# A change to a kernel

A Trainium2 kernel in raw Bass. Each change is traced through the code before it is run; then its result is given, and at the end why.

## The inputs

From the reference program:

~~~python
kernel_name = 'mk_gnn_preln_d2_gnn_r32_9a9099'
~~~

The reference program's inputs, by name, type and shape:

~~~text
x: float32 [50000, 128]
src: int32 [100000]
dst: int32 [100000]
edge_attr_64: float32 [1650000, 64]
L0_gnn_Wl1: float32 [128, 128]
L0_gnn_bl1: float32 [128]
L0_gnn_Wr1: float32 [128, 128]
L0_gnn_Wlh: float32 [2, 128, 128]
L0_gnn_blh: float32 [2, 128]
L0_gnn_Wrh: float32 [2, 128, 128]
L1_gnn_W: float32 [128, 128]
L1_gnn_att_src: float32 [128]
L1_gnn_att_dst: float32 [128]
L1_gnn_bias: float32 [128]
L1_gnn_We: float32 [64, 128]
L1_gnn_be: float32 [128]
~~~

## The kernel

This version passes the check below. Parts that the changes do not touch are left out, as marked.

~~~python
import concourse.bass as bass
from concourse import mybir
from contextlib import ExitStack
F32 = mybir.dt.float32
BF16 = mybir.dt.bfloat16
I32 = mybir.dt.int32
ALU = mybir.AluOpType
ACT = mybir.ActivationFunctionType
AX = mybir.AxisListType
P = 128
N = 50000
E = 100000
D = 128
TILE = 2 * P
NG = -(-N // TILE)
NPAD = NG * TILE
TAIL = N - (NG - 1) * TILE
BEYOND = 1 << 20
NW = 3
SG = 4
NSG = NG // SG
# ... lines 22 to 28 left out
RUN = 5 * P
# ... lines 30 to 37 left out
HALF = NG // 2
UNROLL = 12
WRING = UNROLL // SG * SW
MRING = 2 * SW
RING = 4
DEEP = 12
GRING = UNROLL // SG
NRING = 6
OWN = 7
NT = -(-N // P)
NE = -(-E // P)
TAIL_T = N - (NT - 1) * P
NAT_P, NAT = 125, 800
CW = 132
FAR = float(1 << 18)
NOWHERE = -1000.0
# ... lines 54 to 60 stand in the diff
        if i is not None and off < 0:
            i, off = i - 1, off + UNROLL
        self.i, self.off = i, off
        self.t = off if i is None else UNROLL * i + off
        self.b = off % 2
        self.r = off % RING
# ... lines 67 to 70 left out
        self.there = i is not None or 0 <= off < NG
# ... lines 72 to 76 left out
        self.win = [(own + n) % WRING for n in range(NW)]
        self.mw = [(own + n) % MRING for n in range(NW)]
        self.new = range(0 if self.m == 0 else 1, NW)
        self.parts = range(0 if self.k == 0 else 1, NW)
    def at(self, d):
        return Step(self.i, self.off + d)
    def uses(self, ring):
        return self.off // ring if self.i is None else (UNROLL // ring) * self.i + self.off // ring
def steps(eng, late, body):
    for t in range(NG + late):
        body(Step(None, t))
# ... lines 88 to 102 left out
def wait(eng, sem, value):
    if not isinstance(value, int) or value > 0:
        eng.wait_ge(sem, value)
# ... lines 106 to 110 left out
    def inc(self, instruction, by=1):
# ... lines 112 to 115 left out
    def at(self, n):
        return self.i * self.per + (self.base + n)
# ... lines 118 to 120 left out
def build(nc, x, src, dst, wl1, bl1, wr1, wlh, blh, wrh, w_gat, att_s, att_d, bias, out):
    ctx = ExitStack()
    with ctx:
        def sb(name, shape, dt=F32):
            return ctx.enter_context(nc.sbuf_tensor(name, shape, dt))
        def sem(name):
            return ctx.enter_context(nc.semaphore(name))
        tab = [nc.dram_tensor(f"tab{i}", [NPAD, D], F32).ap() for i in range(2)]
        turned = [nc.dram_tensor(f"turned{i}", [NG * P, TILE], F32).ap() for i in range(2)]
        inv_d = nc.dram_tensor("inv_d", [NG, TILE], F32).ap()
# ... lines 131 to 134 left out
        tab_c = nc.dram_tensor("tab_c", [NPAD, CW], F32).ap()
        x1_d = nc.dram_tensor("x1_d", [NPAD, D], F32).ap()
        ident = sb("ident", [P, P])
# ... lines 138 to 142 left out
        part = sb("part", [P, 2])
        thr = sb("thr", [P, 2])
        eps = sb("eps", [P, 1])
        w_raw = sb("w_raw", [P, 7, P])
        wcat = sb("wcat", [P, LAYERS, 2 * D])
        w_t = sb("w_t", [P, P])
        wg = sb("wg", [P, D + 2])
# ... lines 150 to 161 stand in the diff
        cmp_n = sb("cmp_n", [NAT_P, NAT])
        cmp_m = sb("cmp_m", [NAT_P, NAT])
        first = sb("first", [NAT_P, P])
# ... lines 165 to 177 left out
        in_tile = cut_w[0:HALF, 0:2 * RUN].rearrange("p (q e) -> p q e", q=2)
# ... lines 179 to 182 left out
        deg = sb("deg", [HALF, 2, TILE])
# ... lines 184 to 194 left out
        after = sb("after", [HALF, HWIN, P])
# ... lines 196 to 215 left out
        rows = sb("rows", [P, WRING, CW])
        sage = sb("sage", [P, 8960])
        x_g = sage[:, 0:7168].rearrange("p (r e) -> p r e", r=GR)
        own_t = sage[:, 0:1792].rearrange("p (v e) -> p v e", v=OWN)
        inv_b = sage[:, 1792:2816].rearrange("p (r e) -> p r e", r=RING)
# ... lines 221 to 226 stand in the diff
        h_c = sage[:, 5888:6400].rearrange("p (b j d) -> p b j d", b=2, j=2)
        h_t = sage[:, 6400:6912].rearrange("p (b e) -> p b e", b=2)
        g_c = sage[:, 6912:7968].rearrange("p (r j c) -> p r j c", r=RING, j=2)
        xin = sb("xin", [P, RING, 2, D])
# ... lines 231 to 236 stand in the diff
        own_c = own_w[:, :].rearrange("p (r j c) -> p r j c", r=DEEP, j=2)
        cut = cut_w[:, :].bitcast(BF16).rearrange("p (w n) -> p w n", w=WRING)
        prob = sage[:, 0:4608].rearrange("p (w n) -> p w n", w=MRING)
        node_of = sage[:, 4608:6144].bitcast(BF16).rearrange("p (r e) -> p r e", r=NRING)
        x1c = sage[:, 6144:7680].rearrange("p (r j d) -> p r j d", r=NRING, j=2)
        res = sage[:, 7680:8704].rearrange("p (r j d) -> p r j d", r=RING, j=2)
        part_o = sage[:, 8704:8960].rearrange("p (j d) -> p j d", j=2)
# ... lines 244 to 278 left out
        g_h = spare[:, 1556:1684]
        g_t = spare[:, 1684:1940]
        g_st = sb("g_st", [P, 6])
# ... lines 282 to 311 stand in the diff
            eng.wait_ge(row_ld[g.q], 16 * ((ph - 1) * gathered(g.q, NG) + gathered(g.q, g.t + 1)))
        def own_there(eng, g, ph):
            if ph == 1:
                eng.wait_ge(S["oc_a"], g.t + 1)
            else:
                eng.wait_ge(S[f"ol{g.v}"], 16 * ((ph - 2) * (NG // OWN) + g.uses(OWN) + 1))
        block = ctx.enter_context(nc.Block())
        def pair_rows(a, t):
# ... lines 320 to 325 stand in the diff
            eng.dma_start(d_nat[:, :], dst.rearrange("(p a) -> p a", a=NAT)).then_inc(S["nat_ld"], 16)
            eng.wait_ge(S["const_v"], 1)
            eng.dma_start(d_nxt[0:NAT_P - 1, :],
# ... lines 329 to 337 left out
            for a, to in zip((src, dst), edges):
                eng.dma_start(to[0:E].rearrange("(p a) -> p a", a=NAT), a.rearrange("(p a) -> p a", a=NAT)
                              ).then_inc(S["edge_st"], 16)
            for to in edges:
                eng.dma_start(to[E:EP].rearrange("(p a) -> p a", p=2), pad[:, :]).then_inc(S["edge_st"], 16)
# ... lines 343 to 357 left out
            for n, b in enumerate([bl1, blh[0, :], blh[1, :], bias]):
                eng.dma_start(b_bc[:, n, :], b.partition_broadcast(P)).then_inc(wt, 16)
# ... lines 360 to 363 left out
            for g in range(NSG):
                eng.wait_ge(S["h_a"], g + 1)
# ... lines 366 to 376 left out
            with eng.Else():
                general_sync(eng)
        def fast_sync(eng):
# ... lines 380 to 389 stand in the diff
                for v in range(OWN):
# ... lines 391 to 402 stand in the diff
                            wait(eng, S["ot_done"], g.t - RING + 1)
# ... lines 404 to 426 stand in the diff
                eng.wait_ge(S[f"stx{b}"], 16 * (NG // 2))
            def phase_c(s):
                for g in ahead(s, 4):
                    if g.there:
                        wait(eng, S["res_v"], g.t - DEEP + 1)
                        eng.dma_start(own_c[:, g.q, :, :], node_rows(tab_c, g.t)).then_inc(S[f"cl{g.q}"], 16)
# ... lines 433 to 439 stand in the diff
                    if o.last:
                        eng.dma_start(out[N - TAIL:N, :], res[0:TAIL, o.r, 0, :]).then_inc(S[f"out{o.r}"], 16)
                    else:
                        eng.dma_start(node_rows(out, o.t), res[:, o.r, :, :]).then_inc(S[f"out{o.r}"], 16)
            steps(eng, 8, phase_c)
            for r in range(RING):
                eng.wait_ge(S[f"out{r}"], 16 * NG // RING)
        def gpsimd_program(eng):
            g = S["const_g"]
            eng.memset(ident[:, :], 0.0).then_inc(g, 1)
# ... lines 450 to 454 left out
            eng.memset(shift_m[:, :, :], 0.0).then_inc(S["shift_g"], 1)
            eng.wait_ge(S["shift_g"], 1)
            for k in range(1, GROUP_ROWS):
                eng.affine_select(out=shift_m[:, k - 1, :], in_=shift_m[:, k - 1, :], compare_op=ALU.not_equal,
                                  fill=1.0, base=k, pattern=[[-1, HALF]], channel_multiplier=1).then_inc(S["shift_g"], 1)
            eng.memset(rows[:, :, :], 0.0).then_inc(S["zrow"], 1)
            eng.memset(low[:, :], 0.0).then_inc(S["low_g"], 1)
            eng.memset(g_row[:, :], 0.0).then_inc(S["low_g"], 1)
            eng.memset(g_dst[:, :], 0.0).then_inc(S["low_g"], 1)
            eng.memset(g_sum[:, :], 0.0).then_inc(S["low_g"], 1)
            eng.memset(g_new[:, :], 0.0).then_inc(S["low_g"], 1)
            eng.memset(g_node[:, :], 0.0).then_inc(S["low_g"], 1)
            eng.memset(g_x[:, :], 0.0).then_inc(S["low_g"], 1)
            eng.memset(g_init[:, :, :], 0.0).then_inc(S["low_g"], 1)
            eng.wait_ge(S["low_g"], 8)
            eng.affine_select(out=low[:, :], in_=low[:, :], compare_op=ALU.is_ge, fill=1.0,
                              base=0, pattern=[[1, P]], channel_multiplier=-1).then_inc(S["low_g"], 1)
            eng.memset(g_init[:, 1, D + 1:D + 2], -BIG).then_inc(S["low_g"], 1)
            eng.memset(g_node[:, D:D + 1], 1.0).then_inc(S["low_g"], 1)
# ... lines 474 to 493 left out
            to = [head[:, k, :] for k in range(4)] + [tail[:, 0, :], tail[:, 1, :], head[:, 4, :]]
# ... lines 495 to 504 left out
        def fast_gpsimd(eng):
            eng.wait_ge(S["zrow"], 1)
            eng.wait_ge(S["idx_g"], 1)
            for ph in range(1, LAYERS + 2):
                ka = (ph - 1) * NG
# ... lines 510 to 533 left out
        def scalar_program(eng):
            def weights():
                for n in range(7):
                    eng.wait_ge(S["wt_ps"], n + 1)
                    to = wcat[:, n // 2, (n % 2) * D:(n % 2 + 1) * D] if n < 6 else w_t[:, :]
                    eng.activation(to, bank[n][:, 0:P], ACT.Copy).then_inc(S["wt_cp"], 1)
                eng.activation(wg[:, 0:D], w_raw[:, 6, :], ACT.Copy).then_inc(S["wt_cp"], 1)
                eng.wait_ge(S["wt_ps"], 8)
                eng.activation(wg[:, D:D + 2], bank[0][:, 0:2], ACT.Copy).then_inc(S["wg_cp"], 1)
            for g in range(NSG + 1):
                if g == GAHEAD:
                    weights()
                if g < NSG:
                    eng.wait_ge(S["ln_v"], g + 1)
                    eng.activation(std[:, g % 2, :], mv[:, g % 2, :, 1], ACT.Sqrt, bias=eps[:, 0:1]
                                   ).then_inc(S["ln_a"], 1)
                o = g - 1
                if o >= 0:
                    eng.wait_ge(S["nmr_v"], o + 1)
# ... lines 553 to 555 left out
                    a.then_inc(S["h_a"], 1)
# ... lines 557 to 562 left out
        def fast_scalar(eng):
            def norm_scale(g, k):
                eng.wait_ge(S["ln_v"], k + 1)
                eng.activation(std[:, g.b, 0:2], mv[:, g.b, 0:2, 1], ACT.Sqrt, bias=eps[:, 0:1]
                               ).then_inc(S["ln_a"], 1)
            def norm(g, k, to, tile, at):
                eng.wait_ge(S["nmr_v"], k + 1)
                for j in range(2):
# ... lines 571 to 582 stand in the diff
                    for o in ahead(s, 2):
                        if ph == 1 and o.there:
                            eng.wait_ge(S["ot_done"], o.t + 1)
                            wait(eng, S["dense_done"], o.t - OWN + 1)
                            eng.activation(own_t[:, o.v, :].rearrange("p (n j) -> p j n", j=2),
                                           pair(ps_own[o.b], D, D), ACT.Copy).then_inc(S["oc_a"], 1)
                    o = s.at(-4)
# ... lines 590 to 641 stand in the diff
                    rows_there(eng, s, LAYERS + 1)
                    wait(eng, S["zm_done"], s.t - SG - 2)
                    for w in s.new:
                        a, b = columns(s, w)
                        m = eng.activation(score[:, s.mw[w], a:b], cut[:, s.win[w], a:b], ACT.Identity,
                                           bias=rows[:, s.win[w], D:D + 1])
                    m.then_inc(S["sc_a"], 1)
                o = s.at(-1)
                if o.there:
                    eng.wait_ge(S["mx_v"], o.t + 1)
                    wait(eng, S["br_done"], o.uses(SG) - 1)
                    eng.activation(node_of[:, o.n, :], ps_z[o.t % 3][:, :], ACT.Identity, scale=1.0 / CUT,
                                   bias=ones[:, 0:1]).then_inc(S["mt_a"], 1)
                    if s.k == 0:
                        eng.wait_ge(S["fs_v"], 10 * o.uses(SG) + 5)
                        eng.activation(pself[:, :], dself[:, :], ACT.Exp).then_inc(S["pf_a"], 1)
                o = s.at(-7)
                if o.there:
                    eng.wait_ge(S["hs_v"], 4 * o.uses(SG) + 4)
# ... lines 661 to 669 left out
        def tensor_program(eng):
            eng.wait_ge(S["const_g"], 4)
            eng.wait_ge(S["prep_ld"], 1)
            eng.transpose(bank[7][:, 0:NAT_P], first[:, :], ident[0:NAT_P, 0:NAT_P]).then_inc(S["first_ps"], 1)
# ... lines 674 to 696 left out
        def fast_tensor(eng):
            eng.wait_ge(S["wg_cp"], 1)
            eng.wait_ge(S["idx_g"], 2)
            def sums(s, ph):
                eng.wait_ge(S["mask_done"], (ph - 1) * NG + s.t + 1)
                wait(eng, S["sum_v"], kept(ph, s.t, len(ps_agg[ph])))
                rows_there(eng, s, ph)
                to = ps_agg[ph][s.t % len(ps_agg[ph])]
                for w, a, b in ((1, 0, TILE), (0, 0, P), (2, P, TILE)):
                    c = a if w == 1 else P - a
                    m = eng.matmul(to[:, a:b], rows[:, s.win[w], 0:D], mask[:, s.mw[w], c:c + b - a],
                                   start=(w == 1), stop=(w == 2))
                m.then_inc(S["agg_done"], 1)
            for ph in range(1, LAYERS):
                ka = (ph - 1) * NG
                def phase(s):
                    for o in ahead(s, 3):
                        if ph == 1 and o.there:
                            eng.wait_ge(S[f"x_ld{o.r}"], 16 * (o.uses(RING) + 1))
                            wait(eng, S["oc_a"], o.t - 1)
                            for j in range(2):
                                m = eng.transpose(ps_own[o.b][:, j * P:(j + 1) * P], xin[:, o.r, j, :], ident[:, :])
                            m.then_inc(S["ot_done"], 1)
# ... lines 720 to 722 left out
                    if o.there:
                        own_there(eng, o, ph)
                        eng.wait_ge(S["t_v"], ka + o.t + 1)
                        wait(eng, S["z_a"], kept(ph, o.t, len(ps_zz[ph])))
                        to = ps_zz[ph][o.t % len(ps_zz[ph])][:, 0:TILE]
                        eng.matmul(to, wcat[:, ph - 1, D:2 * D], own_t[:, o.v, :], start=True, stop=False)
                        eng.matmul(to, wcat[:, ph - 1, 0:D], agg_t[:, o.r, :], start=False, stop=True
                                   ).then_inc(S["dense_done"], 1)
# ... lines 731 to 778 stand in the diff
                    for j in range(2):
# ... lines 780 to 788 stand in the diff
                if s.there:
                    eng.wait_ge(S["sc_a"], s.t + 1)
                    wait(eng, S["mt_a"], s.t - 2)
                    for j in range(2):
                        for n in range(2):
                            m = eng.transpose(ps_z[s.t % 3][:, j * TILE + n * P:j * TILE + (n + 1) * P],
                                              score[:, s.mw[j + n], (1 - n) * P:(2 - n) * P], ident[:, :])
# ... lines 796 to 807 left out
                if o.there and s.k == 0:
                    eng.wait_ge(S["mt_a"], o.t + 1)
                    eng.wait_ge(S["fs_v"], 10 * o.uses(SG) + 10)
                    wait(eng, S["hs_v"], 4 * o.uses(SG))
# ... lines 812 to 820 left out
            steps(eng, 8, phase_c)
        def vector_program(eng):
            eng.memset(pad[:, :], BEYOND)
            eng.memset(d_nxt[:, :], N).then_inc(S["const_v"], 1)
# ... lines 825 to 831 stand in the diff
                seq[0] += 1
                ins.then_inc(S["prep_seq"], 1)
                eng.wait_ge(S["prep_seq"], seq[0])
            op(eng.tensor_copy(part[:, :], part_i[:, :]))
            op(eng.tensor_scalar(thr[:, 0:1], part[:, 0:1], 2.0 * TILE, None, ALU.mult))
            op(eng.tensor_scalar(thr[:, 1:2], part[:, 0:1], 2.0 * TILE, float(TILE), ALU.mult, ALU.add))
            eng.wait_ge(S["nat_ld"], 16)
            op(eng.tensor_scalar(first[:, :], ones[0:NAT_P, :], d_nat[:, 0:1], None, ALU.mult))
            eng.sem_inc(S["prep_ld"], 1)
# ... lines 841 to 859 left out
            eng.sem_inc(S["prep_v"], 1)
            def stats_g(g):
                eng.wait_ge(S[f"xg{g % GR}"], 16 * (g // GR + 1))
                wait(eng, S["ln_v"], g)
# ... lines 864 to 918 left out
            eng.sem_inc(S["chain_v"], 1)
# ... lines 920 to 926 left out
            for k in (2, 1):
                to = came[:, 0:1] if k > 1 else lead[:, 0:1]
# ... lines 929 to 1002 left out
        def fast_vector(eng, op, close_up):
            eng.wait_ge(S["low_g"], 11)
            def stats(g, k, tile, at):
                wait(eng, S["ln_v"], k)
# ... lines 1007 to 1009 left out
            def stats_end(g, k):
                eng.wait_ge(S["bn_v"], k + 1)
                if g.i is not None:
                    eng.sem_inc(S["turn_v"], 1)
                for j in range(2):
                    m = eng.bn_aggr(mv[:, g.b, j, :], bst[:, j, :])
                m.then_inc(S["ln_v"], 1)
            def scale(g, k):
                eng.wait_ge(S["ln_a"], k + 1)
                wait(eng, S["h_a"], k - 1)
                eng.reciprocal(rstd[:, g.b, 0:2], std[:, g.b, 0:2]).then_inc(S["rs_v"], 1)
            def shift(g, k):
                eng.wait_ge(S["rs_v"], k + 1)
                eng.scalar_tensor_tensor(nmr[:, g.b, 0:2], mv[:, g.b, 0:2, 0], -1.0, rstd[:, g.b, 0:2], ALU.mult,
                                         ALU.mult).then_inc(S["nmr_v"], 1)
            op(eng.tensor_tensor(in_tile[:, :, :], in_tile[:, :, :], valid[:, :, :], ALU.subtract))
            op(eng.tensor_tensor(w_a[:, :, :], iota[0:HALF, :].unsqueeze(1).to_broadcast([HALF, 2, RUN]),
                                 drel[:, :, :], ALU.subtract))
            op(eng.tensor_tensor(ends[:, :, :], w_a[:, :, :], in_tile[:, :, :], ALU.mult))
            for b in range(MOVES_S):
                close_up(ends, b)
# ... lines 1031 to 1037 stand in the diff
                    return
                a, b = columns(g, w)
                node = dcol[:, bass.ds(g.w + w, 1)]
                if value is None:
                    m = eng.tensor_scalar(to[:, g.mw[w], a:b], io[:, a:b], node, None, ALU.is_equal)
                else:
                    m = eng.tensor_scalar(to[:, g.win[w], a:b], io[:, a:b], node, value, ALU.not_equal, ALU.mult)
                if w == NW - 1:
                    m.then_inc(S[done], 1)
            def mask_part(g, ph, w):
                if g.there:
                    if w == 0:
                        wait(eng, S["agg_done"], kept(ph, g.t, 8))
                    masks(g, mask, iota, "mask_done", w, None)
            def with_own(o, ph):
                ka = (ph - 1) * NG
                eng.wait_ge(S["agg_done"], ka + o.t + 1)
                own_there(eng, o, ph)
                wait(eng, S["dense_done"], kept(ph, o.t, RING))
                ps = ps_agg[ph][o.t % len(ps_agg[ph])]
                eng.tensor_tensor(agg_t[:, o.r, :], ps[:, 0:TILE], own_t[:, o.v, :], ALU.add).then_inc(S["sum_v"], 1)
            def mean(o, ph):
                eng.wait_ge(S["sum_v"], (ph - 1) * NG + o.t + 1)
                eng.wait_ge(S[f"il{o.r}"], 16 * ((ph - 1) * (NG // RING) + o.uses(RING) + 1))
                eng.tensor_tensor(agg_t[:, o.r, :], agg_t[:, o.r, :], inv_b[:, o.r, :], ALU.mult
# ... lines 1063 to 1068 stand in the diff
                    if s.t == 0:
                        for g in (s, s.at(1), s.at(2)):
                            for w in range(NW):
                                mask_part(g, ph, w)
                    if o.there:
                        with_own(o, ph)
                    mask_part(s.at(3), ph, 0)
                    mask_part(s.at(3), ph, 1)
                    mask_part(s.at(3), ph, 2)
                    if o.there:
                        mean(o, ph)
                    f = s.at(-5)
# ... lines 1081 to 1099 stand in the diff
                eng.wait_ge(S[f"sq{v}"], 16 * (LAYERS - 1) * (NG // OWN))
# ... lines 1101 to 1133 stand in the diff
                    eng.tensor_tensor(x1b[:, b.b, :, :], x1[:, b.r, :, :],
# ... lines 1135 to 1141 stand in the diff
                        if w == 0:
                            wait(eng, S["pr_a"], g.t - DEEP + 1)
                        masks(g, cut, iota_b, "cut_v", w, -CUT)
                if s.i is None and s.t == 0:
# ... lines 1146 to 1150 left out
                if front:
                    for n in range(SG):
                        f = s.at(n - SG)
                        eng.wait_ge(S[f"cl{f.q}"], 16 * (f.uses(DEEP) + 1))
# ... lines 1155 to 1158 left out
                    wait(eng, S["br_done"], o.uses(SG))
                    eng.wait_ge(S["mx_v"], o.t + 1)
                    eng.tensor_tensor(top[:, :], mx[:, :], oc[:, :, D], ALU.max).then_inc(fs, 1)
                    wait(eng, S["pf_a"], o.uses(SG))
# ... lines 1163 to 1259 left out
        def general_sync(eng):
            v_base = 0
            eng.wait_ge(S["low_g"], 11)
            for ph in range(LAYERS + 2):
                ld, st = Count(S[f"gn_ld{ph}"]), Count(S[f"gn_st{ph}"])
# ... lines 1265 to 1292 left out
                    eng.sem_inc(S["turn_s"], 1)
# ... lines 1294 to 1297 left out
        def general_gpsimd(eng):
            stored = {0: 32, 1: 32, 2: 32, 3: 48}
            v_base = 0
            for ph in range(LAYERS + 1):
                ld, rw, st = Count(S[f"ge_ld{ph}"]), Count(S[f"ge_rows{ph}"]), Count(S[f"ge_st{ph}"])
# ... lines 1303 to 1416 left out
        def general_vector(eng):
# ... lines 1418 to 1429 left out
            def sums(ph):
                kb = NE * (ph - 1)
                with eng.Fori(0, NE) as i:
                    ev.begin(8, i)
                    def o(ins):
                        ev.inc(ins)
                        eng.wait_ge(S["ge_v"], ev.now())
                    edge_ids(o, i, kb)
                    eng.wait_ge(S["ge_m"], i * 2 + (2 * kb + 1))
                    o(eng.tensor_scalar(same[:, :], bank[0][:, 0:P], df[:, 0:1], None, ALU.is_equal))
                    first_of(o)
                    eng.wait_ge(S["ge_m"], i * 2 + (2 * kb + 2))
                    eng.wait_ge(S[f"ge_rows{ph - 1}"], i * 32 + 32)
                    o(eng.tensor_tensor(g_new[:, 0:D + 1], g_sum[:, 0:D + 1], bank[1][:, 0:D + 1], ALU.add))
                ev.end(NE)
# ... lines 1445 to 1473 left out
            for ph in range(LAYERS + 2):
# ... lines 1475 to 1482 left out
                def body(t, n):
# ... lines 1484 to 1490 left out
                            eng.sem_inc(S["turn_v"], 1)
# ... lines 1492 to 1500 left out
                    elif ph <= LAYERS:
# ... lines 1502 to 1506 left out
                        to = g_node[:, 0:D] if ph < LAYERS else wide[:, :]
# ... lines 1508 to 1555 left out
~~~

## The check

Each version is built for the chip and then run in the instruction-level simulator with its race detector on. The run must end, and the outputs must be finite and agree with the reference within bounds. A version can fail by a data race, a semaphore race, a deadlock, NaN or inf, wrong values, a read of memory that it has not written, or a refusal by the build. The simulator fills memory that was never written with NaN and refuses most reads of bytes that still belong to an earlier tile. The race detector takes semaphore waits and drains, with what follows from them, as order. Queue order serves between TensorE's matmuls and transposes, except in the row-tile case below; on another engine it does not order a compute instruction's write after an earlier compute instruction's read, whatever the distance. It also counts as data races, when nothing orders them, two engines on one PSUM bank and 32-partition quadrant, reads included; two matmuls from different row tiles of one tiling mode into one bank and quadrant; and two Pool instructions in which different Q7 cores both read or both write the same 16 partitions, the cores being counted from each operand's start partition. A wait on an engine's compute instruction covers its earlier compute instructions. Most reads of SBUF or PSUM bytes last written under another tensor's name are refused, padding included.

## Change 1, to the kernel above

~~~diff
--- before.py
+++ after.py
@@ -54,7 +54,6 @@
 BIG = 2.0 ** 126
 CUT = 2.0 ** 100
 LAYERS = 3
-SP = 3
 EP = (E // (RUN + 1) + 2) * (RUN + 1)
 class Step:
     def __init__(self, i, off):
@@ -150,12 +149,6 @@
         att = sb("att", [P, 2])
         b_bc = sb("b_bc", [P, LAYERS + 1, D])
         b_col = sb("b_col", [P, LAYERS - 1])
-        ones_b = sb("ones_b", [P, P], BF16)
-        b_part = sb("b_part", [SP, SP, D], BF16)
-        b_rest = sb("b_rest", [SP, 2, D])
-        b_sum = sb("b_sum", [SP, D])
-        b_row = sb("b_row", [SP, 2, D], BF16)
-        is_part = sb("is_part", [SP, SP])
         d_nat = sb("d_nat", [NAT_P, NAT], I32)
         d_nxt = sb("d_nxt", [NAT_P, NAT], I32)
         s_nat = sb("s_nat", [NAT_P, NAT], I32)
@@ -221,6 +214,7 @@
         agg_t = sage[:, 2816:3840].rearrange("p (r e) -> p r e", r=RING)
         new_t = sage[:, 3840:5632].rearrange("p (v e) -> p v e", v=OWN)
         new_h = sage[:, 5632:6656].rearrange("p (r j d) -> p r j d", r=RING, j=2)
+        w_out = sage[:, 6656:8448].rearrange("p (v j d) -> p v j d", v=OWN, j=2)
         act = sage[:, 3840:4352].rearrange("p (b j d) -> p b j d", b=2, j=2)
         x1 = sage[:, 4352:5376].rearrange("p (r j d) -> p r j d", r=RING, j=2)
         x1b = sage[:, 5376:5888].rearrange("p (b j d) -> p b j d", b=2, j=2)
@@ -231,6 +225,9 @@
         mask = sb("mask", [P, MRING, TILE])
         bst = sb("bst", [P, GJ, 6])
         mv = sb("mv", [P, 2, GJ, 2])
+        t_b = sb("t_b", [P, 2, 2, D])
+        deg_n = sb("deg_n", [P, 4, HALF])
+        inv_n = sb("inv_n", [P, 4, HALF])
         std = sb("std", [P, 2, GJ])
         rstd = sb("rstd", [P, 2, GJ])
         nmr = sb("nmr", [P, 2, GJ])
@@ -282,30 +279,35 @@
         g_mv = sb("g_mv", [P, 2])
         g_out = spare[:, 1940:2068]
         bank = [ctx.enter_context(nc.psum_tensor(f"bank{i}", [P, 512], F32)) for i in range(8)]
-        ps_agg = [None, bank[0:2], bank[0:3], bank[0:2]]
-        ps_zz = [None, bank[3:5], bank[3:6], bank[3:5]]
+        ps_agg = [None, bank[0:2], bank[0:3]]
+        ps_zz = [None, bank[3:5], bank[3:5]]
         ps_own = [bank[2], bank[5]]
+        ps_deg = bank[2]
         ps_n = bank[6:8]
-        ps_g = [bank[2], bank[5]]
+        ps_p = bank[5:8]
+        ps_y = bank[0:4]
+        ps_g = bank[4:6]
         ps_z = [bank[0], bank[1], bank[3]]
         ps_e = bank[2]
         ps_o = bank[4:8]
-        def pair(bk, w=D, stride=D):
-            return bk[:, 0:2 * stride].rearrange("p (j w) -> p j w", j=2)[:, :, 0:w]
+        def pair(bk, w=D, stride=D, at=0):
+            return bk[:, 0:2 * stride].rearrange("p (j w) -> p j w", j=2)[:, :, at:at + w]
         names = ("const_g const_v prep_v prep_ld nat_ld src_ld nxt_ld wt_ld row_ld run_ld "
                  "wt_ps wt_cp first_ps idx_g ix_ps front_d net_v pk_st win_ld end_v deg_v inv_st "
                  "x_ld0 x_ld1 x_ld2 x_ld3 xg0 xg1 xg2 xg3 xg4 xg5 xg6 hg0 hg1 hg2 hg3 hg4 hg5 hg6 ol0 ol1 ol2 ol3 ol4 ol5 ol6 il0 il1 il2 il3 ot_done oc_a mask_done agg_done "
-                 "sum_v t_v l_v z_a n_cp sq0 sq1 sq2 sq3 sq4 sq5 sq6 b_v ln_v ln_a rs_v nmr_v h_a tr_done ht_cp dense_done wg_done g_cp st0 st1 st2 "
+                 "sum_v t_v l_v y_v w_v z_a dn_ps dn_v n_cp sq0 sq1 sq2 sq3 sq4 sq5 sq6 b_v ln_v ln_a rs_v nmr_v h_a tr_done ht_cp dense_done wg_done g_cp st0 st1 st2 "
                  "st3 x1_v x1b_v stx0 stx1 "
                  "one_v turn cl0 cl1 cl2 cl3 cl4 cl5 cl6 cl7 cl8 cl9 cl10 cl11 cx0 cx1 cx2 cx3 cx4 cx5 cut_v sc_a zm_done "
                  "mx_v mt_a fs_v pf_a br_done hs_v pr_a t1_v "
                  "pv_done res_v cd_v bn_v out0 out1 out2 out3 zrow flag_v flag_ps wg_cp flag_rdy "
-                 "ge_v ge_a ge_m gn_v gn_a "
-                 "gn_m low_g edge_st prep_seq turn_v turn_s chain_v chain_ps shift_g").split()
+                 "ge_v ge_a "
+                 "low_g edge_st prep_seq turn_v turn_s chain_v chain_ps shift_g").split()
         S = {n: sem(n) for n in names}
         general = [f"ge_{n}{k}" for k in range(LAYERS + 1) for n in ("ld", "rows", "st")]
         general += [f"gn_{n}{k}" for k in range(LAYERS + 2) for n in ("ld", "st")]
         main = [f"{n}{k}" for n, ring in (("ol", OWN), ("sq", OWN), ("il", RING), ("cl", RING)) for k in range(ring)]
+        general += ["ge_m", "gn_v", "gn_a", "gn_m"]
+        main += ["dn_v", "y_v", "w_v", "dn_ps"]
         S.update((n, S[of]) for n, of in zip(general, main, strict=True))
         row_ld = [sem(f"row_ld{q}") for q in range(DEEP)]
         def rows_there(eng, g, ph):
@@ -320,6 +322,9 @@
             return a[t * TILE:(t + 1) * TILE, :].rearrange("(p j) d -> p j d", j=2)
         def kept(ph, t, ring):
             return (ph - 1) * NG + max(t - ring + 1, 0)
+        def of_node(a, t):
+            u, q = t // 2, t % 2
+            return [a[:, 2 * q + j, u:u + 1] for j in range(2)]
         def node_rows(a, t):
             return a[bass.ds(t * TILE, TILE), :].rearrange("(j p) d -> p j d", j=2)
         def sync_program(eng):
@@ -380,10 +385,9 @@
             def load_x(s):
                 ld = S[f"x_ld{s.r}"]
                 if s.last:
-                    eng.dma_start(xin[0:TAIL // 2, s.r, :, :],
-                                  x[N - TAIL:N, :].rearrange("(p j) d -> p j d", j=2)).then_inc(ld, 16)
+                    eng.dma_start(xin[0:TAIL, s.r, 0, :], x[N - TAIL:N, :]).then_inc(ld, 16)
                 else:
-                    eng.dma_start(xin[:, s.r, :, :], pair_rows(x, s.t)).then_inc(ld, 16)
+                    eng.dma_start(xin[:, s.r, :, :], node_rows(x, s.t)).then_inc(ld, 16)
             for g in range(GR):
                 eng.wait_ge(S[f"hg{g}"], 16 * len(range(g, NSG, GR)))
             for ph in range(1, LAYERS + 1):
@@ -391,12 +395,16 @@
                     wait(eng, S[f"sq{v}"], 16 * (ph - 1) * (NG // OWN))
                 def load(g):
                     if ph > 1:
-                        wait(eng, S["dense_done"], kept(ph, g.t, OWN))
+                        wait(eng, S["dense_done" if ph < LAYERS else "agg_done"], kept(ph, g.t, OWN))
                         eng.dma_start(own_t[:, g.v, :], turned[(ph - 1) % 2][g.t * P:(g.t + 1) * P, :]
                                       ).then_inc(S[f"ol{g.v}"], 16)
-                    wait(eng, S["t_v"], kept(ph, g.t, RING))
-                    eng.dma_start(inv_b[:, g.r, :], inv_d[g.t, :].partition_broadcast(P)
-                                  ).then_inc(S[f"il{g.r}"], 16)
+                    if ph < LAYERS:
+                        wait(eng, S["t_v"], kept(ph, g.t, RING))
+                        eng.dma_start(inv_b[:, g.r, :], inv_d[g.t, :].partition_broadcast(P)
+                                      ).then_inc(S[f"il{g.r}"], 16)
+                    else:
+                        wait(eng, S["x1_v"], g.t - RING + 1)
+                        load_x(g)
                 def phase(s):
                     for g in ahead(s, 5):
                         if ph == 1 and g.there:
@@ -404,23 +412,19 @@
                             eng.dma_start(xin[:, g.r, :, :], pair_rows(tab[0], g.t)).then_inc(S[f"x_ld{g.r}"], 16)
                     if ph == 1 and s.t == 0:
                         eng.wait_ge(S["deg_v"], 1)
-                        eng.dma_start(inv_d[:, :].rearrange("(u q) e -> u (q e)", q=2),
-                                      deg[:, :, :].rearrange("u q e -> u (q e)")).then_inc(S["inv_st"], 16)
+                        eng.dma_start(inv_d[:, :].rearrange("(u q) e -> u q e", q=2), in_tile[:, :, 0:TILE]
+                                      ).then_inc(S["inv_st"], 16)
                         eng.wait_ge(S["inv_st"], 16)
                     for g in ahead(s, 2):
                         if g.there:
                             load(g)
-                    g = s.at(-2)
-                    if ph == LAYERS and g.there:
-                        wait(eng, S["x1_v"], g.t - RING + 1)
-                        load_x(g)
-                    o = s.at(-6)
+                    o = s.at(-4)
                     if ph == LAYERS and o.there:
                         eng.wait_ge(S["x1b_v"], o.t + 1)
                         eng.dma_start(pair_rows(x1_d, o.t), x1b[:, o.b, :, :]).then_inc(S[f"stx{o.b}"], 16)
                 if ph == LAYERS:
-                    eng.wait_ge(S["oc_a"], NG)
-                steps(eng, 6 if ph == LAYERS else 0, phase)
+                    eng.wait_ge(S["ot_done"], NG)
+                steps(eng, 4 if ph == LAYERS else 0, phase)
             for r in range(RING):
                 eng.wait_ge(S[f"st{r}"], 16 * (LAYERS * NG // RING))
             for b in range(2):
@@ -433,7 +437,7 @@
                 g = s.at(-3)
                 if g.there:
                     wait(eng, S["res_v"], g.t - NRING + 1)
-                    eng.dma_start(x1c[:, g.n, :, :], node_rows(x1_d, g.t)).then_inc(S[f"cx{g.n}"], 16)
+                    eng.dma_start(x1c[:, g.n, :, :], pair_rows(x1_d, g.t)).then_inc(S[f"cx{g.n}"], 16)
                 o = s.at(-8)
                 if o.there:
                     eng.wait_ge(S["res_v"], o.t + 1)
@@ -571,12 +575,18 @@
                     a = eng.activation(to[:, j, :], tile[:, at, j, :], ACT.Relu,
                                        bias=nmr[:, g.b, j:j + 1], scale=rstd[:, g.b, j:j + 1])
                 a.then_inc(S["h_a"], 1)
-            def store_t(o, ph, done):
-                eng.wait_ge(done, max(ph - 1, 0) * NG + o.t + 1)
-                eng.dma_start(turned[ph % 2][o.t * P:(o.t + 1) * P, :], new_t[:, o.v, :]).then_inc(S[f"sq{o.v}"], 16)
-            def store_h(o, ph, done):
-                eng.wait_ge(done, max(ph - 1, 0) * NG + o.t + 1)
-                eng.dma_start(pair_rows(tab[ph % 2], o.t), new_h[:, o.r, :, :]).then_inc(S[f"st{o.r}"], 16)
+            def store_t(o, ph):
+                if ph == 1:
+                    eng.wait_ge(S["l_v"], o.t + 1)
+                    of = new_t[:, o.v, :]
+                else:
+                    eng.wait_ge(S["w_v"], o.t + 1)
+                    of = w_out[:, o.v, :, :].rearrange("p j d -> p (j d)")
+                eng.dma_start(turned[ph % 2][o.t * P:(o.t + 1) * P, :], of).then_inc(S[f"sq{o.v}"], 16)
+            def store_h(o, ph):
+                eng.wait_ge(S["n_cp"], (ph - 1) * NG + o.t + 1)
+                to = pair_rows(tab[1], o.t) if ph == 1 else node_rows(tab[0], o.t)
+                eng.dma_start(to, new_h[:, o.r, :, :]).then_inc(S[f"st{o.r}"], 16)
             for ph in range(1, LAYERS):
                 ka = (ph - 1) * NG
                 def phase(s):
@@ -590,52 +600,60 @@
                     if o.there:
                         eng.wait_ge(S["dense_done"], ka + o.t + 1)
                         wait(eng, S["tr_done"], kept(ph, o.t, OWN))
-                        wait(eng, S[f"sq{o.v}"], 16 * ((ph - 1) * (NG // OWN) + o.uses(OWN)))
+                        if ph == 1:
+                            wait(eng, S[f"sq{o.v}"], 16 * o.uses(OWN))
+                        else:
+                            wait(eng, S[f"sq{o.v}"], 16 * (NG // OWN))
                         eng.activation(new_t[:, o.v, :], ps_zz[ph][o.t % len(ps_zz[ph])][:, 0:TILE], ACT.Identity,
                                        bias=b_col[:, ph - 1:ph]).then_inc(S["z_a"], 1)
                     o = s.at(-8)
                     if o.there:
                         eng.wait_ge(S["tr_done"], ka + o.t + 1)
                         wait(eng, S[f"st{o.r}"], 16 * ((ph - 1) * (NG // RING) + o.uses(RING)))
-                        eng.activation(new_h[:, o.r, :, :], pair(ps_n[o.b], D, D), ACT.Copy).then_inc(S["n_cp"], 1)
-                        store_t(o, ph, S["l_v"])
+                        of = pair(ps_n[o.b], D, D) if ph == 1 else pair(ps_p[o.t % len(ps_p)], D, TILE)
+                        eng.activation(new_h[:, o.r, :, :], of, ACT.Copy).then_inc(S["n_cp"], 1)
+                        if ph == 1:
+                            store_t(o, ph)
                     if s.at(-9).there:
-                        store_h(s.at(-9), ph, S["n_cp"])
-                steps(eng, 9, phase)
+                        store_h(s.at(-9), ph)
+                    if ph > 1 and s.at(-10).there:
+                        store_t(s.at(-10), ph)
+                steps(eng, 9 if ph == 1 else 10, phase)
             ka = (LAYERS - 1) * NG
             for v in range(OWN):
                 eng.wait_ge(S[f"sq{v}"], 16 * (LAYERS - 1) * (NG // OWN))
             for r in range(RING):
                 eng.wait_ge(S[f"st{r}"], 16 * (LAYERS - 1) * (NG // RING))
             def phase_3(s):
-                o = s.at(-4)
+                o = s.at(-1)
                 if o.there:
-                    eng.wait_ge(S["dense_done"], ka + o.t + 1)
+                    eng.wait_ge(S["agg_done"], ka + o.t + 1)
                     wait(eng, S["x1_v"], o.t - 1)
-                    eng.activation(act[:, o.b, :, :], pair(ps_zz[LAYERS][o.b], D, D), ACT.Copy).then_inc(S["z_a"], 1)
-                if s.at(-5).there:
-                    norm_scale(s.at(-5), NSG + s.t - 5)
-                o = s.at(-6)
+                    eng.activation(act[:, o.b, :, :].rearrange("p j d -> p (j d)"), ps_y[o.t % len(ps_y)][:, 0:TILE],
+                                   ACT.Copy).then_inc(S["z_a"], 1)
+                o = s.at(-3)
                 if o.there:
                     wait(eng, S["tr_done"], ka + o.t - 1)
                     norm(o, NSG + o.t, h_c[:, o.b, :, :], x1, o.r)
-                o = s.at(-8)
+                if s.at(-2).there:
+                    norm_scale(s.at(-2), NSG + s.t - 2)
+                o = s.at(-5)
                 if o.there:
                     eng.wait_ge(S["tr_done"], ka + o.t + 1)
                     wait(eng, S["wg_done"], o.t - 1)
                     eng.activation(h_t[:, o.b, :], ps_n[o.b][:, 0:TILE], ACT.Copy).then_inc(S["ht_cp"], 1)
-                o = s.at(-10)
+                o = s.at(-7)
                 if o.there:
                     eng.wait_ge(S["wg_done"], o.t + 1)
                     eng.wait_ge(S[f"st{o.r}"], 16 * ((LAYERS - 1) * (NG // RING) + o.uses(RING)))
                     eng.activation(g_c[:, o.r, :, 0:D + 2], pair(ps_g[o.b], D + 2, TILE), ACT.Copy
                                    ).then_inc(S["g_cp"], 1)
-                o = s.at(-11)
+                o = s.at(-8)
                 if o.there:
                     eng.wait_ge(S["g_cp"], o.t + 1)
-                    eng.dma_start(pair_rows(tab_c, o.t), g_c[:, o.r, :, :]).then_inc(S[f"st{o.r}"], 16)
+                    eng.dma_start(node_rows(tab_c, o.t), g_c[:, o.r, :, :]).then_inc(S[f"st{o.r}"], 16)
             eng.wait_ge(S["one_v"], 1)
-            steps(eng, 11, phase_3)
+            steps(eng, 8, phase_3)
             def phase_c(s):
                 if s.there:
                     eng.wait_ge(S["cut_v"], s.t + 1)
@@ -731,48 +749,55 @@
                     o = s.at(-7)
                     if o.there:
                         eng.wait_ge(S["l_v"], ka + o.t + 1)
-                        wait(eng, S["n_cp"], kept(ph, o.t, 2))
-                        for j in range(2):
-                            m = eng.transpose(ps_n[o.b][:, j * P:(j + 1) * P],
-                                              new_t[:, o.v, :].rearrange("p (n j) -> p j n", j=2)[:, j, :],
-                                              ident[:, :])
+                        wait(eng, S["n_cp"], kept(ph, o.t, 2 if ph == 1 else len(ps_p)))
+                        if ph == 1:
+                            for j in range(2):
+                                m = eng.transpose(ps_n[o.b][:, j * P:(j + 1) * P],
+                                                  new_t[:, o.v, :].rearrange("p (n j) -> p j n", j=2)[:, j, :],
+                                                  ident[:, :])
+                        else:
+                            wait(eng, S["w_v"], o.t - len(ps_p) + 1)
+                            for j in range(2):
+                                m = eng.matmul(ps_p[o.t % len(ps_p)][:, j * TILE:(j + 1) * TILE], new_t[:, o.v, j * P:(j + 1) * P],
+                                               wcat[:, LAYERS - 1, :], start=True, stop=True)
                         m.then_inc(S["tr_done"], 1)
                 steps(eng, 7, phase)
                 if ph == 1:
                     eng.wait_ge(S["oc_a"], NG)
+                    for q in range(2):
+                        for j in range(2):
+                            at = (2 * q + j) * HALF
+                            m = eng.transpose(ps_deg[:, at:at + HALF], deg[:, q, j * P:(j + 1) * P], ident[0:HALF, 0:HALF])
+                    m.then_inc(S["dn_ps"], 1)
                     eng.wait_ge(S["sum_v"], NG)
                     eng.wait_ge(S["z_a"], NG)
+                    eng.wait_ge(S["dn_v"], 1)
             ka = (LAYERS - 1) * NG
             eng.wait_ge(S["sum_v"], ka)
             eng.wait_ge(S["z_a"], ka)
             eng.wait_ge(S["n_cp"], ka)
-            eng.wait_ge(S["b_v"], 1)
+            eng.wait_ge(S["w_v"], NG)
             def phase_3(s):
                 if s.there:
-                    sums(s, LAYERS)
-                o = s.at(-3)
-                if o.there:
-                    own_there(eng, o, LAYERS)
-                    eng.wait_ge(S["t_v"], ka + o.t + 1)
-                    eng.wait_ge(S["z_a"], kept(LAYERS, o.t, 2))
-                    to = ps_zz[LAYERS][o.b]
-                    eng.matmul(to[:, 0:TILE], ones_b[0:SP, :], b_row[:, :, :].rearrange("p j d -> p (j d)"),
-                               start=True, stop=False)
+                    own_there(eng, s, LAYERS)
+                    wait(eng, S["z_a"], kept(LAYERS, s.t, len(ps_y)))
+                    to = ps_y[s.t % len(ps_y)]
+                    eng.matmul(to[:, 0:TILE], ident[:, :], own_t[:, s.v, :], start=True, stop=False)
+                    eng.wait_ge(S["mask_done"], ka + s.t + 1)
+                    rows_there(eng, s, LAYERS)
                     for j in range(2):
-                        of_j = to[:, j * D:(j + 1) * D]
-                        eng.matmul(of_j, own_t[:, o.v, :].rearrange("p (n j) -> p j n", j=2)[:, j, :],
-                                   wcat[:, LAYERS - 1, D:2 * D], start=False, stop=False)
-                        m = eng.matmul(of_j, agg_t[:, o.r, :].rearrange("p (n j) -> p j n", j=2)[:, j, :],
-                                       wcat[:, LAYERS - 1, 0:D], start=False, stop=(j == 1))
-                    m.then_inc(S["dense_done"], 1)
-                o = s.at(-7)
+                        for n in range(2):
+                            m = eng.matmul(to[:, j * D:(j + 1) * D], mask[:, s.mw[j + n], (1 - n) * P:(2 - n) * P],
+                                           rows[:, s.win[j + n], 0:D], start=False, stop=(j == 1 and n == 1))
+                    m.then_inc(S["agg_done"], 1)
+                o = s.at(-4)
                 if o.there:
                     eng.wait_ge(S["h_a"], NSG + o.t + 1)
                     wait(eng, S["ht_cp"], o.t - 1)
                     for j in range(2):
                         m = eng.transpose(ps_n[o.b][:, j * P:(j + 1) * P], h_c[:, o.b, j, :], ident[:, :])
                     m.then_inc(S["tr_done"], 1)
-                o = s.at(-9)
+                o = s.at(-6)
                 if o.there:
                     eng.wait_ge(S["ht_cp"], o.t + 1)
                     wait(eng, S["g_cp"], o.t - 1)
@@ -780,9 +805,8 @@
                         m = eng.matmul(ps_g[o.b][:, j * TILE:j * TILE + D + 2], h_t[:, o.b, j * P:(j + 1) * P],
                                        wg[:, :], start=True, stop=True)
                     m.then_inc(S["wg_done"], 1)
-            steps(eng, 9, phase_3)
+            steps(eng, 6, phase_3)
             eng.wait_ge(S["g_cp"], NG)
-            eng.wait_ge(S["sum_v"], LAYERS * NG)
             eng.wait_ge(S["ht_cp"], NG)
             eng.wait_ge(S["z_a"], LAYERS * NG)
             def phase_c(s):
@@ -825,7 +849,6 @@
             eng.memset(ones[:, :], 1.0).then_inc(S["const_v"], 1)
             eng.memset(eps[:, :], 1e-5).then_inc(S["const_v"], 1)
             eng.memset(stat[:, :], 0.0).then_inc(S["const_v"], 1)
-            eng.memset(ones_b[:, :], 1.0).then_inc(S["const_v"], 1)
             eng.wait_ge(S["const_g"], 4)
             seq = [0]
             def op(ins):
@@ -1031,7 +1054,7 @@
             op(eng.tensor_copy(deg[:, :, 0:1], ends[:, :, 0:1]))
             op(eng.tensor_tensor(deg[:, :, 1:TILE], ends[:, :, 1:TILE], ends[:, :, 0:TILE - 1], ALU.subtract))
             op(eng.tensor_scalar(deg[:, :, :], deg[:, :, :], 1.0, 1.0, ALU.add, ALU.max))
-            op(eng.reciprocal(deg[:, :, :], deg[:, :, :]))
+            op(eng.reciprocal(in_tile[:, :, 0:TILE], deg[:, :, :]))
             eng.sem_inc(S["deg_v"], 1)
             def masks(g, to, io, done, w, value):
                 if w not in g.new:
@@ -1063,6 +1086,17 @@
                                   ).then_inc(S["t_v"], 1)
             def leaky(at):
                 eng.scalar_tensor_tensor(at, at, 0.01, at, ALU.mult, ALU.max).then_inc(S["l_v"], 1)
+            def weigh(f):
+                eng.wait_ge(S["n_cp"], NG + f.t + 1)
+                eng.tensor_tensor(t_b[:, f.b, :, :], pair(ps_p[f.t % len(ps_p)], D, TILE, D),
+                                  b_bc[:, LAYERS - 1, :].unsqueeze(1).to_broadcast([P, 2, D]), ALU.add
+                                  ).then_inc(S["b_v"], 1)
+                eng.wait_ge(S["b_v"], f.t + 1)
+                wait(eng, S[f"sq{f.v}"], 16 * (NG // OWN + f.uses(OWN)))
+                for j, n in enumerate(of_node(deg_n, f.t)):
+                    m = eng.scalar_tensor_tensor(w_out[:, f.v, j, :], t_b[:, f.b, j, :], n, new_h[:, f.r, j, :],
+                                                 ALU.mult, ALU.add)
+                m.then_inc(S["w_v"], 1)
             for ph in range(1, LAYERS):
                 def phase(s):
                     o = s.at(-1)
@@ -1081,19 +1115,15 @@
                     if f.there:
                         eng.wait_ge(S["z_a"], (ph - 1) * NG + f.t + 1)
                         leaky(new_t[:, f.v, :])
-                steps(eng, 5, phase)
-            for k in range(SP):
-                op(eng.tensor_scalar(is_part[:, k:k + 1], part[0:SP, 0:1], float(k), None, ALU.is_equal))
-            op(eng.tensor_copy(b_rest[:, 0, :], b_bc[0:SP, LAYERS - 1, :]))
-            for k in range(SP):
-                op(eng.tensor_copy(b_part[:, k, :], b_rest[:, k % 2, :]))
-                if k < SP - 1:
-                    op(eng.tensor_tensor(b_rest[:, (k + 1) % 2, :], b_rest[:, k % 2, :], b_part[:, k, :], ALU.subtract))
-            op(eng.tensor_scalar(b_sum[:, :], b_part[:, 0, :], is_part[:, 0:1], None, ALU.mult))
-            op(eng.scalar_tensor_tensor(b_sum[:, :], b_part[:, 1, :], is_part[:, 1:2], b_sum[:, :], ALU.mult, ALU.add))
-            op(eng.scalar_tensor_tensor(b_sum[:, :], b_part[:, 2, :], is_part[:, 2:3], b_sum[:, :], ALU.mult, ALU.add))
-            op(eng.tensor_copy(b_row[:, 0, :], b_sum[:, :]))
-            eng.tensor_copy(b_row[:, 1, :], b_sum[:, :]).then_inc(S["b_v"], 1)
+                    f = s.at(-9)
+                    if ph > 1 and f.there:
+                        weigh(f)
+                if ph > 1:
+                    eng.wait_ge(S["dn_ps"], 1)
+                    op(eng.tensor_copy(deg_n[:, :, :].rearrange("p k u -> p (k u)"), ps_deg[:, 0:4 * HALF]))
+                    op(eng.reciprocal(inv_n[:, :, :], deg_n[:, :, :]))
+                    eng.sem_inc(S["dn_v"], 1)
+                steps(eng, 5 if ph == 1 else 9, phase)
             for r in range(RING):
                 eng.wait_ge(S[f"st{r}"], 16 * (LAYERS - 1) * (NG // RING))
             for v in range(OWN):
@@ -1101,33 +1131,30 @@
             eng.memset(g_c[:, :, :, D + 2:CW], 1.0).then_inc(S["one_v"], 1)
             def phase_3(s):
                 ka = (LAYERS - 1) * NG
-                o, f = s.at(-1), s.at(-5)
+                f = s.at(-2)
                 if s.t == 0:
                     for g in (s, s.at(1), s.at(2)):
                         for w in range(NW):
                             mask_part(g, LAYERS, w)
-                if o.there:
-                    with_own(o, LAYERS)
+                mask_part(s.at(3), LAYERS, 0)
                 if f.there:
                     eng.wait_ge(S["z_a"], ka + f.t + 1)
-                    leaky(act[:, f.b, :, :])
-                mask_part(s.at(3), LAYERS, 0)
+                    y = act[:, f.b, :, :]
+                    eng.scalar_tensor_tensor(y, y, 0.01, y, ALU.mult, ALU.max).then_inc(S["y_v"], 1)
+                mask_part(s.at(3), LAYERS, 1)
                 if f.there:
-                    eng.wait_ge(S["l_v"], ka + f.t + 1)
+                    eng.wait_ge(S["y_v"], f.t + 1)
                     eng.wait_ge(S[f"x_ld{f.r}"], 16 * (NG // RING + f.uses(RING) + 1))
                     wait(eng, S["h_a"], NSG + f.t - RING + 1)
-                    eng.tensor_tensor(x1[:, f.r, :, :], act[:, f.b, :, :], xin[:, f.r, :, :], ALU.add
-                                      ).then_inc(S["x1_v"], 1)
-                mask_part(s.at(3), LAYERS, 1)
-                if o.there:
-                    mean(o, LAYERS)
+                    for j, n in enumerate(of_node(inv_n, f.t)):
+                        m = eng.scalar_tensor_tensor(x1[:, f.r, j, :], act[:, f.b, j, :], n, xin[:, f.r, j, :],
+                                                     ALU.mult, ALU.add)
+                    m.then_inc(S["x1_v"], 1)
+                mask_part(s.at(3), LAYERS, 2)
                 if f.there:
                     eng.wait_ge(S["x1_v"], f.t + 1)
                     stats(f, NSG + f.t, x1, f.r)
-                mask_part(s.at(3), LAYERS, 2)
-                if f.there:
-                    stats_end(f, NSG + f.t)
-                b = s.at(-6)
+                b = s.at(-3)
                 if b.there:
                     scale(b, NSG + b.t)
                     wait(eng, S[f"stx{b.b}"], 16 * b.uses(2))
@@ -1135,7 +1162,9 @@
                                       b_bc[:, LAYERS, :].unsqueeze(1).to_broadcast([P, 2, D]), ALU.add
                                       ).then_inc(S["x1b_v"], 1)
                     shift(b, NSG + b.t)
-            steps(eng, 6, phase_3)
+                if f.there:
+                    stats_end(f, NSG + f.t)
+            steps(eng, 3, phase_3)
             def phase_c(s):
                 def cut_part(g, w):
                     if g.there:
~~~

### Trace

1. Hunks in order.
- `SP`, the bf16 bias split and `ones_b` go.
- `w_out` is added as a view of `sage` 6656:8448; `t_b`, `deg_n`, `inv_n` are new SBUF.
- PSUM: `ps_zz[2]` = banks 3-4, `ps_deg` = bank 2, `ps_p` = banks 5-7, `ps_y` = 0-3, `ps_g` = 4-5.
- Semaphores `y_v w_v dn_ps dn_v` are added; four `ge_m`/`gn_*` become aliases.
- Sync: `load_x` by `node_rows`, no `inv_b` load in phase 3, `inv_d` from `in_tile`, later loads and stores at new lags.
- Scalar: `store_t`/`store_h` per phase, PSUM copies from `ps_p`, new phase 3 lags.
- Tensor: `new_t @ wcat` in phase 2, degree transposes, identity plus mask matmuls in phase 3.
- Vector: the `ones_b` memset goes, the reciprocal target changes, `weigh` and the `dn_v` block are added, phase 3 is rewritten.

2. Constants: NG = 196, TAIL = 80, HALF = 98, NG//OWN = 28, NG//RING = 49. Is the algebra the same? Before: leaky((sum+own)·inv·Wl + own·Wr + b). Now `w_out` = (h·Wr + b)·deg + h·Wl, neighbours contribute h·Wl from `tab[0]`, and leaky is positively homogeneous, so multiplying by `inv_n` afterwards gives the same value. `deg` is the count plus one, above zero. Columns 0:D of `wcat[:, 2, :]` are Wl and D:2D Wr, as the old matmuls used them; `new_h` takes the first half and `t_b` the second (`at=D`). Equal up to rounding.

3. Node layout. In phase 2 `new_t[:, v, j*P:(j+1)*P]` puts node j·128+p on partition p. `of_node` picks `deg_n[:, 2q+j, u]`, and `deg[:, q, j*P:...]` was transposed into column block 2q+j, column u, with t = 2u+q: same node. `turned` row p holds (j d), read back into `own_t` and passed through `ident`. `tab[0]`, `xin`, `tab_c` go by `node_rows`. `x1_d` is written and read by `pair_rows`, a consistent permutation. The tail puts 80 rows in `xin[0:80, 3, 0, :]`; the rest holds older finite data and feeds only pad nodes.

4. Mask matmuls. The old `sums` uses window 0 with columns P:2P for the first half, window 1 for both, window 2 with 0:P for the second half. New: j=0 takes windows 0 (P:2P) and 1 (0:P); j=1 takes windows 1 (P:2P) and 2 (0:P). Match. The identity matmul with `start=True` covers all 256 columns; the later four add, as the Trainium skill states for `has_written`. The whole group stays in one bank of `ps_y`.

5. Degree block. Tensor waits `oc_a` ≥ 196, so bank 2 is free, transposes four [98,128] pieces into columns 0:392 of 512, then waits `dn_v`. Vector, after phase 1, waits `dn_ps`, copies, takes the reciprocal and increments `dn_v`. Vector's phase 1 needs nothing after the transposes, so no cycle. `ps_agg[2]` reuses bank 2 only after `dn_v`. `deg` was written before any `mask_done` that tensor waited on. `in_tile` columns 0:256 are last read by the `ends` product, whose `op` waits. Later writes of `cut` follow `il` waits, and those loads follow `inv_st` ≥ 16.

6. `ps_p`, phase 2. Tile t uses bank 5+t%3. For t=3, tensor waits `n_cp` ≥ 197 and `w_v` ≥ 1: scalar and vector are done with tile 0. At t=0, `n_cp` ≥ 196 frees banks 6 and 7, `oc_a` frees bank 5. Vector reads tile t only after `n_cp` ≥ 196+t+1, so scalar and vector never meet on the bank.

7. Can scalar overwrite `new_h[r]` while `weigh` reads it? Its own waits are `st` and `tr_done`, not `w_v`. For tile t+4, `tr_done` follows tensor's wait `w_v` ≥ t+2, which includes tile t. Closed transitively.

8. `t_b` has two slots: the write for t+2 follows the reads for t on the same queue. Queue order does not serve, but `weigh` of t+1 waited `b_v` ≥ t+2, an increment issued after those reads. `w_out[v]` is refilled only after `sq` ≥ 16·(28+uses). Tile 7 waits 16·29: phase 2's first store there.

9. Phase 3 own loads wait `agg_done` ≥ 392 for t=0..6, though phase 2's last reader of `own_t` is the dense matmul. Is that early? Sync first waits every `sq{v}` ≥ 16·2·28, all 196 phase 2 stores, each behind dense. Closed. From t=7 on, `agg_done` ≥ 393 names tile 0, whose group now reads `own_t`.

10. Progress in phase 2. Tensor step u, tile u-7, needs `w_v` of tile u-10, made at vector step u-1. That step needs `n_cp` of u-10 (scalar step u-2, tensor step u-3) and `z_a` of tile u-6. Scalar step u-2 stores tile u-12, weighed at vector step u-3. The steps fall. The dense offset is in a line left out; the scalar lag and the phase order do not point to a cycle. Ends: tensor 202, vector 204, scalar 205 for tile 195, as the `steps` arguments 7, 9, 10 give.

11. Progress in phase 3. Vector step s reads `z_a` of s-2 (scalar s-1) and `ln_a` of s-3 (scalar s-1). Scalar step s needs `agg_done` of s-1, `nmr_v` of s-3 and `ln_v` of s-2, all by vector step s, plus `tr_done` of s-5 and `wg_done` of s-7 (tensor s-1). Tensor step s needs `h_a` of s-4, `ht_cp` of s-6 and `g_cp` of s-8, all scalar s-1. Sync step s needs `x1_v` ≥ s-1, vector step s. Acyclic.

12. Phase 3 buffers. `act` slot: scalar waits `x1_v` ≥ t-1. `x1`: `h_a` frees tile t-4, and vector's own `x1b` read of t-4 precedes a `y_v` wait. `mv`: `bn_aggr` for tile u-2 follows the `bn_v` wait, issued after `shift` of u-4; scalar's read is behind `ln_a`. `nmr`: `scale` waits `h_a` of two tiles back. `xin`: `x1_v` ≥ t-3. Tensor's entry waits (`sum_v`, `z_a`, `n_cp` at 392, `w_v` 196) free banks 0 to 7. `ps_y` waits `z_a` ≥ 392+t-3. `h_t` and `g_c` overlap `w_out`; both writers wait on `sq` for phase 2.

13. Counts. Alias lists have 26 names on each side for `strict=True`. `const_v` falls from five to four; the only printed wait is 1. Semaphore total is unchanged. SBUF grows: t_b 2048 + deg_n 1568 + inv_n 1568 = 5184 bytes against about 3084 freed; the total cannot be formed. `sum_v` and `dense_done` stop in phase 3; printed later waits on them are gone. The gpsimd gather waits are left out.

14. Operands. PSUM plus SBUF inputs on vector, `[P,1]` fp32 pointers, 256-column fp32 outputs inside one bank: legal by the Trainium skill's PSUM page (one matmul in one bank, one PSUM input to VectorE).

15. Weighing: no fault is found. The riskiest access is `new_h` reuse against `weigh`, closed by `wait(eng, S["w_v"], o.t - len(ps_p) + 1)` ahead of `tr_done`. Residual risk sits in unprinted waits and space. The forecast is a pass.

Verdict before the run: it passes the check (chance of passing: 83 in 100).

### Result

The version passed the check. It also gave the right result on a Trainium2 chip.

## Why change 1 passed

A near version failed with a data race:

~~~text
PsumBankConflict: PSUM bank conflict (core 0): Activation READ(bank6) and the earlier DVE READ(bank6) both use PSUM bank 6, partitions 0-31, and nothing orders them: the earlier instruction is DVE instruction #2089 and engine Activation is only synchronized with DVE instructions through #2073.
Prior Instruction I-39591 : DVE TensorTensor wait:S[tr_done]>=197 out=[dt.float32@t_b_set:[[512, 128], [1, 256]]] in=[dt.float32@bank6_set+128:[[512, 128], [256, 2], [1, 128]], dt.float32@b_bc_set+256:[[512, 128], [0, 2], [1, 128]]] op=AluOpType.add  update:S[b_v]++1
[cut]
~~~

From that version to this one (the hunks that bear on the fault; 3 others are left out):

~~~diff
--- before.py
+++ after.py
@@ -281,8 +281,9 @@
         bank = [ctx.enter_context(nc.psum_tensor(f"bank{i}", [P, 512], F32)) for i in range(8)]
         ps_agg = [None, bank[0:2], bank[0:3]]
-        ps_zz = [None, bank[3:5], bank[3:6]]
+        ps_zz = [None, bank[3:5], bank[3:5]]
         ps_own = [bank[2], bank[5]]
         ps_deg = bank[2]
         ps_n = bank[6:8]
+        ps_p = bank[5:8]
         ps_y = bank[0:4]
         ps_g = bank[4:6]
@@ -610,13 +611,13 @@
                         eng.wait_ge(S["tr_done"], ka + o.t + 1)
                         wait(eng, S[f"st{o.r}"], 16 * ((ph - 1) * (NG // RING) + o.uses(RING)))
-                        eng.activation(new_h[:, o.r, :, :], pair(ps_n[o.b], D, D if ph == 1 else TILE), ACT.Copy
-                                       ).then_inc(S["n_cp"], 1)
+                        of = pair(ps_n[o.b], D, D) if ph == 1 else pair(ps_p[o.t % len(ps_p)], D, TILE)
+                        eng.activation(new_h[:, o.r, :, :], of, ACT.Copy).then_inc(S["n_cp"], 1)
                         if ph == 1:
                             store_t(o, ph)
                     if s.at(-9).there:
                         store_h(s.at(-9), ph)
-                        if ph > 1:
-                            store_t(s.at(-9), ph)
-                steps(eng, 9, phase)
+                    if ph > 1 and s.at(-10).there:
+                        store_t(s.at(-10), ph)
+                steps(eng, 9 if ph == 1 else 10, phase)
             ka = (LAYERS - 1) * NG
             for v in range(OWN):
@@ -749,5 +750,5 @@
                     if o.there:
                         eng.wait_ge(S["l_v"], ka + o.t + 1)
-                        wait(eng, S["n_cp"], kept(ph, o.t, 2))
+                        wait(eng, S["n_cp"], kept(ph, o.t, 2 if ph == 1 else len(ps_p)))
                         if ph == 1:
                             for j in range(2):
@@ -756,7 +757,7 @@
                                                   ident[:, :])
                         else:
-                            wait(eng, S["w_v"], o.t - 1)
+                            wait(eng, S["w_v"], o.t - len(ps_p) + 1)
                             for j in range(2):
-                                m = eng.matmul(ps_n[o.b][:, j * TILE:(j + 1) * TILE], new_t[:, o.v, j * P:(j + 1) * P],
+                                m = eng.matmul(ps_p[o.t % len(ps_p)][:, j * TILE:(j + 1) * TILE], new_t[:, o.v, j * P:(j + 1) * P],
                                                wcat[:, LAYERS - 1, :], start=True, stop=True)
                         m.then_inc(S["tr_done"], 1)
@@ -1087,8 +1088,6 @@
                 eng.scalar_tensor_tensor(at, at, 0.01, at, ALU.mult, ALU.max).then_inc(S["l_v"], 1)
             def weigh(f):
-                eng.wait_ge(S["tr_done"], NG + f.t + 1)
-                prod = ps_n[f.b][:, :].rearrange("p (j w) -> p j w", j=2)
-                wait(eng, S["w_v"], f.t - 1)
-                eng.tensor_tensor(t_b[:, f.b, :, :], prod[:, :, D:2 * D],
+                eng.wait_ge(S["n_cp"], NG + f.t + 1)
+                eng.tensor_tensor(t_b[:, f.b, :, :], pair(ps_p[f.t % len(ps_p)], D, TILE, D),
                                   b_bc[:, LAYERS - 1, :].unsqueeze(1).to_broadcast([P, 2, D]), ALU.add
                                   ).then_inc(S["b_v"], 1)
@@ -1096,5 +1095,5 @@
                 wait(eng, S[f"sq{f.v}"], 16 * (NG // OWN + f.uses(OWN)))
                 for j, n in enumerate(of_node(deg_n, f.t)):
-                    m = eng.scalar_tensor_tensor(w_out[:, f.v, j, :], t_b[:, f.b, j, :], n, prod[:, j, 0:D],
+                    m = eng.scalar_tensor_tensor(w_out[:, f.v, j, :], t_b[:, f.b, j, :], n, new_h[:, f.r, j, :],
                                                  ALU.mult, ALU.add)
                 m.then_inc(S["w_v"], 1)
~~~

The likeliest break was ScalarE and VectorE reading one bank in phase 2. The Trainium skill's PSUM page counts two engines' reads on one bank and quadrant as a collision.

In the near version `weigh` read the bank after waits on `tr_done` and on VectorE's own `w_v`, with no wait on ScalarE's `n_cp`. The message shows `wait:S[tr_done]>=197`, that is 196+0+1, so tile 0 in bank6, read from column 128. ScalarE's copy `pair(ps_n[o.b], D, D if ph == 1 else TILE)` starts after the same `tr_done`, so nothing separated the two readers. The conflicting Activation is likely tile 0's copy; the message, which is cut, does not show it.

Here the order holds both ways. `eng.wait_ge(S["n_cp"], NG + f.t + 1)` puts VectorE's read after ScalarE's copy of that tile. The next user of the bank is tile t+3: TensorE waits `wait(eng, S["w_v"], o.t - len(ps_p) + 1)`, which is t+1 and includes tile t, and ScalarE's copy follows through `tr_done`. The first half of the product is now taken from `new_h`, so the two `scalar_tensor_tensor` instructions no longer read PSUM. The same `w_v` wait keeps `new_h[r]` from being refilled early: tile t+4 needs t+2.

The trace in hindsight. The forecast was right. Step 6 decided it, with "scalar and vector never meet on the bank"; step 7 closes the `new_h` reuse that the fix added.

Step 11 has one false attribution: "agg_done of s-1, nmr_v of s-3 and ln_v of s-2, all by vector step s". `agg_done` is incremented by TensorE, for tile s-1 at tensor step s-1; the order still falls, so the conclusion stands.

Left-out lines carried part of step 10 (the dense offset) and step 13 (gather waits, the SBUF total). The pass settles those doubts for the simulator and build, and the chip run gave the right result.

To carry over. When a change makes VectorE read a PSUM bank that ScalarE also copies from, check that one engine waits for the other's read, and that the next write to the bank waits for both; a shared wait on the matmul orders neither reader against the other.
